# Tap split between TensorE and VectorE changed to 4/5 taps, and the TensorE convolution, transpose and logit loops regrouped

A Trainium2 kernel in raw Bass, reviewed for correctness before it was run.

## The reference

~~~python
import numpy as np
import jax
import jax.numpy as jnp
def _softmax(x, axis=-1):
    return jax.nn.softmax(x, axis=axis)
def _gelu(x):
    return jax.nn.gelu(x, approximate=True)
def _silu(x):
    return jax.nn.silu(x)
def _sigmoid(x):
    return jax.nn.sigmoid(x)
def _layernorm(x, axis=-1, eps=1e-05):
    m = jnp.mean(x, axis=axis, keepdims=True)
    v = jnp.var(x, axis=axis, keepdims=True)
    return (x - m) / jnp.sqrt(v + eps)
def _scatter_add(tgt, idx, src, axis=0):
    return tgt.at[idx].add(src)
def _segment_sum(src, seg, n):
    return jax.ops.segment_sum(src, seg, n)
kernel_name = 'mk_adaln_ffn_d1_seqx_r2_c54201'
def setup_inputs(seed: int=0):
    np.random.seed(seed)
    _w = jnp.asarray
    def _rec_inputs():
        import jax
        import jax.numpy as jnp
        _rk = jax.random.key(seed)
        x = -0.000125 + 0.9999 * jax.random.normal(jax.random.fold_in(_rk, 1), (8, 512, 1024), jnp.float32)
        _lenS = 512 - jax.random.randint(jax.random.fold_in(_rk, 7), (8,), 0, max(1, 512 // 4) + 1, jnp.int32)
        _lenS2 = 512 - jax.random.randint(jax.random.fold_in(_rk, 8), (8,), 0, max(1, 512 // 4) + 1, jnp.int32)
        cond_2048 = 0.000782532 + 0.100527 * jax.random.normal(jax.random.fold_in(_rk, 11), (8, 1024), jnp.float32)
        return (x, cond_2048)
    x, cond_2048 = _rec_inputs()
    def _L0_cond_setup():
        import jax, jax.numpy as jnp
        import numpy as np
        key = jax.random.key(seed)
        k1, k2, k3 = jax.random.split(key, 3)
        B, L, D, K = (4, 2048, 1024, 4)
        x = jax.random.normal(k1, (B, L, D), dtype=jnp.float32)
        w = jax.random.normal(k2, (K, 1, D), dtype=jnp.float32) * 0.1
        b = jax.random.normal(k3, (D,), dtype=jnp.float32) * 0.1
        return {'x': x, 'w': w, 'b': b}
    _L0_cond_all = _L0_cond_setup()
    _L0_cond_in = {k: v for k, v in _L0_cond_all.items() if k in ('b',)}
    del _L0_cond_all
    def _L0_ffn_setup():
        import jax, jax.numpy as jnp
        import numpy as np
        B, S, H, E = (2, 2048, 1024, 8)
        key = jax.random.key(seed)
        k1, k2, k3 = jax.random.split(key, 3)
        x = jax.random.normal(k1, (B, S, H), dtype=jnp.float32)
        w_router = jax.random.normal(k2, (E, H), dtype=jnp.float32) * (1.0 / np.sqrt(H))
        w_experts = jax.random.normal(k3, (E, H, H), dtype=jnp.float32) * (1.0 / np.sqrt(H))
        return {'x': x, 'w_router': w_router, 'w_experts': w_experts}
    _L0_ffn_all = _L0_ffn_setup()
    _L0_ffn_in = {k: v for k, v in _L0_ffn_all.items() if k in ('w_router', 'w_experts')}
    del _L0_ffn_all
    return {'x': x, 'cond_2048': cond_2048, 'L0_cond_b': _L0_cond_in['b'], 'L0_ffn_w_router': _L0_ffn_in['w_router'], 'L0_ffn_w_experts': _L0_ffn_in['w_experts']}
def reference(x, cond_2048, L0_cond_b, L0_ffn_w_router, L0_ffn_w_experts):
    import jax
    import jax.numpy as jnp
    def _L0_cond_ref(x, w, b):
        import jax, jax.numpy as jnp
        import numpy as np
        K = w.shape[0]
        D = x.shape[-1]
        y = jax.lax.conv_general_dilated(x, w, window_strides=(1,), padding=[(K - 1, 0)], feature_group_count=D, dimension_numbers=('NWC', 'WIO', 'NWC'))
        return y + b
    def _L0_ffn_ref(x, w_router, w_experts):
        import jax, jax.numpy as jnp
        import numpy as np
        B, S, H, E = (2, 2048, 1024, 8)
        logits = jnp.einsum('bsh,eh->bse', x, w_router)
        idx = jnp.argmax(logits, axis=-1)
        all_out = jnp.einsum('bsh,efh->bsef', x, w_experts)
        out = jnp.take_along_axis(all_out, idx[:, :, None, None], axis=2)[:, :, 0, :]
        return out
    x = x + _L0_ffn_ref(_L0_cond_ref(x, cond_2048[:, None, :], L0_cond_b), L0_ffn_w_router, L0_ffn_w_experts)
    return x
_drawn_inputs = setup_inputs
def setup_inputs(seed=0):
    import zlib
    import numpy as np
    out = dict(_drawn_inputs(seed))
    spreads = {}
    factors = {}
    for name, (base, spread) in spreads.items():
        noise = np.random.default_rng([zlib.crc32(name.encode()), seed]).standard_normal(out[name].shape)
        drawn = base * np.exp(spread * noise) if base else spread * noise
        out[name] = jnp.asarray(drawn.astype(out[name].dtype))
    for name, factor in factors.items():
        out[name] = (out[name] * factor).astype(out[name].dtype)
    return out
~~~

## The kernel before

This version passed the check below.

~~~python
from contextlib import ExitStack
import numpy as np
import concourse.bass as bass
from concourse import mybir
ALU = mybir.AluOpType
ACT = mybir.ActivationFunctionType
AX = mybir.AxisListType
F32 = mybir.dt.float32
F32R = mybir.dt.float32r
BF16 = mybir.dt.bfloat16
I32 = mybir.dt.int32
U32 = mybir.dt.uint32
P = 128
BATCH, SEQ, H, TAPS, EXPERTS = 8, 512, 1024, 8, 8
TOKENS = BATCH * SEQ
HC = H // P
TILES = TOKENS // P
PAD = TAPS - 1
HALF = 512
GROUP = 2
GROUPS = BATCH // GROUP
TPG = GROUP * SEQ // P
MOST_SLOTS = (TOKENS + EXPERTS * (P - 1)) // P
RING = 2
ROUNDS = -(-MOST_SLOTS // RING)
SLOTS = ROUNDS * RING + 1
HI, LO = 0, 1
WBUFS = 2
RAW = HC
W_SIZE = 2 * HC * H
PE_COUNT = [0, 0, 5, 5, 0, 0, 5, 5]
PE_TAPS = [list(range(n)) for n in PE_COUNT]
ACT_TAP = TAPS - 1
DVE_TAPS = [[k for k in range(TAPS) if k >= n and (n or k != ACT_TAP)] for n in PE_COUNT]
PE_CHUNKS = [c for c in range(HC) if PE_COUNT[c]]
N_PE = len(PE_CHUNKS)
assert N_PE % 2 == 0
DIAG = {ck: n for n, ck in enumerate((c, k) for c in range(HC) for k in PE_TAPS[c])}
LAG = 4
C_IDENT, C_BEFORE, C_ONES, C_IOTA = 0, P, 2 * P, 3 * P
C_FIRST = 4 * P
C_SLOT = C_FIRST + EXPERTS
C_TILE = C_SLOT + SLOTS
C_ROW = C_TILE + TILES
C_SPLIT = C_ROW + 1
C_CARRY = C_SPLIT + TILES
N_CONST = C_CARRY + EXPERTS * TILES
def shape_constants():
    c = np.zeros((P, N_CONST), np.float32)
    c[:, C_IDENT:C_IDENT + P] = np.eye(P)
    c[:, C_BEFORE:C_BEFORE + P] = np.triu(np.ones((P, P)), 1)
    c[:, C_ONES:C_ONES + P] = 1.0
    c[:, C_IOTA:C_IOTA + P] = np.arange(P)
    c[:, C_FIRST:C_FIRST + EXPERTS] = EXPERTS - np.arange(EXPERTS)
    c[:, C_SLOT:C_SLOT + SLOTS] = np.arange(SLOTS)
    c[:, C_TILE:C_TILE + TILES] = np.arange(TILES) + 1
    c[:, C_ROW] = np.arange(P)
    c[:, C_SPLIT:C_SPLIT + TILES] = P * np.arange(TILES)
    c[:, C_CARRY:C_CARRY + EXPERTS * TILES] = (np.arange(EXPERTS * TILES) % TILES > 0)
    return c
def dve_schedule():
    lanes = [[(c, k) for c in range(n, HC, 2) for k in DVE_TAPS[c]] for n in range(2)]
    order, last, done = [], {}, {}
    for n in range(max(map(len, lanes))):
        for lane in lanes:
            if n < len(lane):
                c, k = lane[n]
                order.append((c, k, last.get(c)))
                last[c] = len(order) - 1
                done[c] = len(order)
    return order, done
DVE_ORDER, DVE_DONE = dve_schedule()
DVE_PER_GROUP = len(DVE_ORDER)
def build(nc, x_t, x_rows, conv_w, conv_b, router, experts, consts, out):
    ctx = ExitStack()
    with ctx:
        def sb(name, shape, dt=F32):
            return ctx.enter_context(nc.sbuf_tensor(name, shape, dt))
        def sem(name):
            return ctx.enter_context(nc.semaphore(name))
        y_dram = nc.dram_tensor("y_dram", [TOKENS, H], F32, kind="Internal").ap()
        x_size, y_size = HC * GROUP * (PAD + SEQ), HC * GROUP * SEQ
        w_at = -(-nc.sbuf_base // 32) * 32
        w_all = sb("w_all", [P, max(WBUFS * W_SIZE, (WBUFS - 1) * W_SIZE + x_size + y_size)], F32R)
        assert nc.sbuf_base >= w_at + 4 * WBUFS * W_SIZE
        conv_at = w_at + 4 * (WBUFS - 1) * W_SIZE
        x_sb = nc.alloc_sbuf_tensor_at("x_sb", [P, HC, GROUP, PAD + SEQ], F32, offset=conv_at)
        y_t = nc.alloc_sbuf_tensor_at("y_t", [P, HC, GROUP, SEQ], F32, offset=conv_at + 4 * x_size)
        w_raw = sb("w_raw", [P, RAW, H])
        rows = sb("rows", [P, 2 * RING, H])
        y_row, x_row = rows[:, 0:RING, :], rows[:, RING:2 * RING, :]
        stage = [rows[:, 2 * n:2 * n + 2, :].rearrange("p a n -> p (a n)").rearrange("p (j n) -> p j n", j=TPG)
                 for n in range(2)]
        ys_at = -(-nc.sbuf_base // 32) * 32
        ys = sb("ys", [P, 2, RING, HC, P], F32R)
        assert len(DIAG) * P <= 2 * RING * HC * P and nc.sbuf_base >= ys_at + 4 * 2 * RING * HC * P
        diag = nc.alloc_sbuf_tensor_at("diag", [P, len(DIAG), P], F32, offset=ys_at)
        cst = sb("cst", [P, N_CONST])
        taps = sb("taps", [P, HC, TAPS])
        bias = sb("bias", [P, HC])
        wr = sb("wr", [P, HC, EXPERTS])
        logits = sb("logits", [P, TILES, EXPERTS])
        top = sb("top", [P, TILES])
        pick = sb("pick", [P, TILES, EXPERTS])
        place = sb("place", [P, EXPERTS, TILES])
        chosen = sb("chosen", [P, TILES, EXPERTS], BF16)
        before = sb("before", [P, 2 * P], BF16)
        scan = sb("scan", [P, EXPERTS, TILES])
        small = sb("small", [P, 6, EXPERTS])
        many = sb("many", [P, EXPERTS, TILES])
        pos = sb("pos", [P, TILES])
        pos_i = sb("pos_i", [P, 3, TILES], I32)
        slot_cmp = sb("slot_cmp", [P, SLOTS, EXPERTS])
        slot_f = sb("slot_f", [P, SLOTS])
        slot_expert = sb("slot_expert", [P, SLOTS], I32)
        slot_first = sb("slot_first", [P, SLOTS], I32)
        ids = sb("ids", [P, 4, SLOTS])
        ids_i = sb("ids_i", [P, SLOTS], I32)
        idx = sb("idx", [P, 2, RING], I32)
        last_round = sb("last_round", [P, 3], I32)
        full_rounds = sb("full_rounds", [P, 1], I32)
        w_sb = w_all[:, 0:WBUFS * W_SIZE]
        ident = cst[:, C_IDENT:C_IDENT + P]
        x_flat = x_sb[:, :, :, :].rearrange("p c b s -> p (c b s)")
        nA, nB = TILES * P // 2, TILES * SLOTS
        row_hot = x_flat[:, 0:nA].bitcast(BF16).rearrange("p (t r) -> p t r", t=TILES)
        slot_hot = x_flat[:, nA:nA + nB].bitcast(BF16).rearrange("p (t s) -> p t s", t=TILES)
        slot_eq = x_flat[:, nA + nB:nA + 2 * nB].rearrange("p (t s) -> p t s", t=TILES)
        ps = ctx.enter_context(nc.psum_tensor("ps", [P, 8, HALF], F32))
        conv_ps = [ps[:, 2 * n:2 * n + 2, :] for n in range(2)]
        logit_ps = ps[:, 4, 0:TILES * EXPERTS].rearrange("p (t e) -> p t e", t=TILES)
        rank_ps = ps[:, 0, 0:EXPERTS * TILES]
        total_ps = ps[:, 1, 0:EXPERTS * TILES]
        ids_ps = ps[:, 2, 0:2 * SLOTS]
        turn_ps = [ps[:, 6 + h, :] for h in range(2)]
        turn_both = ps[:, 6:8, :].rearrange("p a n -> p (a n)")
        out_ps = [ps[:, 2 * k:2 * k + 2, :].rearrange("p a n -> p (a n)") for k in range(RING)]
        taps_in = sem("taps_in")
        bias_in = sem("bias_in")
        ident_in = sem("ident_in")
        const_in = sem("const_in")
        router_in = sem("router_in")
        before_ready = sem("before_ready")
        diag_ready = sem("diag_ready")
        pads_zero = sem("pads_zero")
        x_in = [sem(f"x_in{c}") for c in range(HC)]
        conv_mm = sem("conv_mm")
        conv_seed = sem("conv_seed")
        taps_done = sem("taps_done")
        turned = sem("turned")
        turn_copied = sem("turn_copied")
        logit_done = sem("logit_done")
        y_out = [sem(f"y_out{n}") for n in range(2)]
        route_step = sem("route_step")
        chosen_ready = sem("chosen_ready")
        ranked = sem("ranked")
        slot_known = sem("slot_known")
        hot_ready = sem("hot_ready")
        row_hot_ready = sem("row_hot_ready")
        ids_done = sem("ids_done")
        slots_ready = sem("slots_ready")
        ids_ready = sem("ids_ready")
        raw_in = [sem(f"raw_in{n}") for n in range(RAW)]
        w_hi = sem("w_hi")
        w_split = sem("w_split")
        idx_ready = sem("idx_ready")
        dma_allowed = sem("dma_allowed")
        y_got = [sem(f"y_got{n}") for n in range(RING)]
        x_got = [sem(f"x_got{n}") for n in range(RING)]
        ys_turned = sem("ys_turned")
        ys_hi = sem("ys_hi")
        ys_lo = sem("ys_lo")
        gemm_done = sem("gemm_done")
        res_done = sem("res_done")
        row_out = [sem(f"row_out{n}") for n in range(RING)]
        block = ctx.enter_context(nc.Block())
        TURN_LATE = 2
        HOT = 8
        LOW_FIRST = 4
        HIGH_SECOND = 4
        def pe_units(g, c):
            return g * N_PE + sum(m <= c for m in PE_CHUNKS)
        @block.sync
        def _(sp):
            def load_x(g, c):
                src = x_t[g, c] if isinstance(g, int) else x_t[bass.ds(g, 1), c].rearrange("g p b s -> (g p) b s")
                sp.dma_start(x_sb[:, c, :, PAD:], src).then_inc(x_in[c], 16)
            def load_raw(e, c, first):
                if not first:
                    sp.wait_ge(w_split, e * HC + (c + 1 - RAW))
                src = (experts[e, :, c, :] if isinstance(e, int)
                       else experts[bass.ds(e, 1), :, c, :].rearrange("e p f -> (e p) f"))
                sp.dma_start(w_raw[:, c % RAW, :], src).then_inc(raw_in[c % RAW], 16)
            def store_y(g, m):
                sp.wait_ge(turn_copied, (g * HC + 2 * m + 2) * 2)
                sp.dma_start(y_dram[bass.ds(g * (TPG * P), TPG * P), 2 * m * P:(2 * m + 2) * P]
                             .rearrange("(j p) n -> p j n", p=P), stage[m % 2]).then_inc(y_out[m % 2], 16)
            sp.dma_start(taps[:, :, :], conv_w).then_inc(taps_in, 16)
            load_x(0, 0)
            sp.dma_start(bias[:, :], conv_b).then_inc(bias_in, 16)
            load_x(0, 1)
            sp.dma_start(ident, consts[:, C_IDENT:C_IDENT + P]).then_inc(ident_in, 16)
            load_x(0, PE_CHUNKS[0])
            sp.dma_start(wr[:, :, :], router).then_inc(router_in, 16)
            for c in range(2, HC):
                if c != PE_CHUNKS[0]:
                    load_x(0, c)
            sp.dma_start(cst[:, P:], consts[:, P:]).then_inc(const_in, 16)
            for c in range(HC):
                load_raw(0, c, True)
            with sp.Fori(0, GROUPS - 1) as g:
                for c in range(HC):
                    sp.wait_ge(taps_done, g * DVE_PER_GROUP + DVE_DONE[c])
                    load_x(g + 1, c)
                    if c % 2 == 1 and c > 2:
                        store_y(g, (c - 3) // 2)
                store_y(g, HC // 2 - 1)
            for m in range(HC // 2):
                store_y(GROUPS - 1, m)
            with sp.Fori(1, EXPERTS) as e:
                for c in range(HC):
                    load_raw(e, c, False)
        @block.scalar
        def _(act):
            act.wait_ge(pads_zero, 1)
            nc.scalar.activation(top[:, 0:PAD], x_sb[:, 0, 0, 0:PAD], ACT.Identity)
            act.wait_ge(taps_in, 16)
            act.wait_ge(bias_in, 16)
            def seed(g, c, first):
                if not first:
                    act.wait_ge(turned, ((g - 1) * HC + c + 1) * 2)
                if PE_COUNT[c]:
                    act.wait_ge(conv_mm, pe_units(g, c))
                    nc.scalar.activation(y_t[:, c, :, :], conv_ps[PE_CHUNKS.index(c) % 2], ACT.Identity,
                                         bias=bias[:, c:c + 1]).then_inc(conv_seed, 1)
                else:
                    act.wait_ge(x_in[c], (g + 1) * 16)
                    nc.scalar.activation(y_t[:, c, :, :], x_sb[:, c, :, ACT_TAP:ACT_TAP + SEQ], ACT.Identity,
                                         bias=bias[:, c:c + 1], scale=taps[:, c, ACT_TAP:ACT_TAP + 1]).then_inc(conv_seed, 1)
            def copy_out(g, c, first):
                for h in range(2):
                    act.wait_ge(turned, (g * HC + c) * 2 + h + 1)
                    if c % 2 == 0 and h == 0 and not (first and c < 4):
                        act.wait_ge(y_out[c // 2 % 2], g * 32 + c // 4 * 16)
                    nc.scalar.copy(stage[c // 2 % 2][:, 4 * h:4 * h + 4, c % 2 * P:(c % 2 + 1) * P],
                                   turn_ps[h].rearrange("p (j n) -> p j n", j=TPG // 2)).then_inc(turn_copied, 1)
            def high(e, buf, c):
                act.wait_ge(raw_in[c % RAW], (e * (HC // RAW) + (c // RAW + 1)) * 16)
                nc.scalar.copy(w_sb[:, bass.ds(buf * W_SIZE + c * H, H)], w_raw[:, c % RAW, :]).then_inc(w_hi, 1)
            for c in range(HC):
                seed(0, c, True)
                if c >= LAG:
                    copy_out(0, c - LAG, True)
            with act.Fori(1, GROUPS) as g:
                for c in range(HC):
                    seed(g, c, False)
                    copy_out(g - (c < LAG), (c - LAG) % HC, False)
            for c in range(HC):
                high(0, 0, c)
            for c in range(LAG, HC):
                copy_out(GROUPS - 1, c, False)
            act.wait_ge(ids_ready, 1)
            for c in range(HIGH_SECOND):
                high(1, 1, c)
            act.wait_ge(slots_ready, 1)
            def slot(i, k, first):
                t = i * RING + k
                act.wait_ge(ys_turned, t + 1)
                if not first:
                    act.wait_ge(gemm_done, i * RING + (k + 1 - RING))
                nc.scalar.copy(ys[:, HI, k, :, :].rearrange("p c s -> p (c s)"), turn_both).then_inc(ys_hi, 1)
                if first and k == 0:
                    for c in range(HIGH_SECOND, HC):
                        high(1, 1, c)
                if first:
                    return
                new = act.value_load(slot_first[0:1, bass.ds(t - 1, 1)], min_val=0, max_val=1)
                with act.If(new == 1):
                    e = act.value_load(slot_expert[0:1, bass.ds(t - 1, 1)], min_val=1, max_val=EXPERTS - 2)
                    act.wait_ge(gemm_done, t - 1)
                    for c in range(HC):
                        high(e + 1, (e + 1) % WBUFS, c)
            for k in range(RING):
                slot(0, k, True)
            last = act.value_load(last_round[0:1, 2:3], min_val=0, max_val=ROUNDS - 1)
            with act.Fori(1, ROUNDS) as i:
                with act.If(i < last + 1):
                    for k in range(RING):
                        slot(i, k, False)
        @block.vector
        def _(dve):
            nc.vector.memset(x_sb[:, :, :, 0:PAD], 0.0).then_inc(pads_zero, 1)
            dve.wait_ge(taps_in, 16)
            dve.wait_ge(pads_zero, 1)
            with dve.Fori(0, GROUPS) as g:
                for c, k, before in DVE_ORDER:
                    if before is None:
                        dve.wait_ge(x_in[c], (g + 1) * 16)
                        dve.wait_ge(conv_seed, g * HC + c + 1)
                    else:
                        dve.wait_ge(taps_done, g * DVE_PER_GROUP + before + 1)
                    y = y_t[:, c, :, :]
                    nc.vector.scalar_tensor_tensor(out=y, in0=x_sb[:, c, :, k:k + SEQ], scalar=taps[:, c, k:k + 1],
                                                   in1=y, op0=ALU.mult, op1=ALU.add).then_inc(taps_done, 1)
            def low(e, buf, c):
                dve.wait_ge(w_hi, e * HC + c + 1)
                nc.vector.tensor_tensor(w_sb[:, bass.ds(buf * W_SIZE + (HC + c) * H, H)], w_raw[:, c % RAW, :],
                                        w_sb[:, bass.ds(buf * W_SIZE + c * H, H)].bitcast(F32), ALU.subtract
                                        ).then_inc(w_split, 1)
            for c in range(LOW_FIRST):
                low(0, 0, c)
            steps = [0]
            def step(ins):
                steps[0] += 1
                ins.then_inc(route_step, 1)
                dve.wait_ge(route_step, steps[0])
            def per_token(a):
                return a.unsqueeze(2).to_broadcast([P, TILES, EXPERTS])
            def per_tile(a):
                return a.unsqueeze(1).to_broadcast([P, TILES, EXPERTS])
            dve.wait_ge(logit_done, GROUPS * HC)
            dve.wait_ge(const_in, 16)
            step(nc.vector.tensor_copy(logits[:, :, :], logit_ps))
            step(nc.vector.tensor_reduce(top[:, :], logits[:, :, :], AX.X, ALU.max))
            step(nc.vector.tensor_tensor(pick[:, :, :], logits[:, :, :], per_token(top[:, :]), ALU.is_equal))
            step(nc.vector.tensor_tensor(pick[:, :, :], pick[:, :, :], per_tile(cst[:, C_FIRST:C_FIRST + EXPERTS]), ALU.mult))
            step(nc.vector.tensor_reduce(top[:, :], pick[:, :, :], AX.X, ALU.max))
            step(nc.vector.tensor_scalar(top[:, :], top[:, :], 1.0, None, ALU.max))
            nc.vector.tensor_tensor(chosen[:, :, :], per_token(top[:, :]), per_tile(cst[:, C_FIRST:C_FIRST + EXPERTS]),
                                    ALU.is_equal).then_inc(chosen_ready, 1)
            dve.wait_ge(ranked, 1)
            flat = scan[:, :, :].rearrange("p e t -> p (e t)")
            step(nc.vector.tensor_tensor_scan(flat, cst[:, C_CARRY:C_CARRY + EXPERTS * TILES], total_ps, 0.0, ALU.mult, ALU.add))
            step(nc.vector.tensor_tensor(many[:, :, :], scan[:, :, TILES - 1].unsqueeze(2).to_broadcast([P, EXPERTS, TILES]),
                                         cst[:, C_SPLIT:C_SPLIT + TILES].unsqueeze(1).to_broadcast([P, EXPERTS, TILES]),
                                         ALU.is_gt))
            step(nc.vector.tensor_reduce(small[:, 2, :], many[:, :, :], AX.X, ALU.add))
            step(nc.vector.tensor_scalar(small[:, 2, :], small[:, 2, :], 1.0, None, ALU.max))
            end, start = small[:, 0, :], small[:, 3, :]
            step(nc.vector.tensor_tensor_scan(end, cst[:, C_ONES:C_ONES + EXPERTS], small[:, 2, :], 0.0, ALU.mult, ALU.add))
            step(nc.vector.tensor_tensor(start, end, small[:, 2, :], ALU.subtract))
            step(nc.vector.scalar_tensor_tensor(out=place[:, :, :], in0=start.unsqueeze(2).to_broadcast([P, EXPERTS, TILES]),
                                                scalar=float(P), in1=scan[:, :, :], op0=ALU.mult, op1=ALU.add))
            step(nc.vector.tensor_tensor(place[:, :, :].rearrange("p e t -> p (e t)"), rank_ps,
                                         place[:, :, :].rearrange("p e t -> p (e t)"), ALU.add))
            step(nc.vector.tensor_tensor(pick[:, :, :], place[:, :, :].rearrange("p e t -> p t e"), chosen[:, :, :], ALU.mult))
            step(nc.vector.tensor_reduce(pos[:, :], pick[:, :, :], AX.X, ALU.add))
            step(nc.vector.tensor_copy(pos_i[:, 0, :], pos[:, :]))
            step(nc.vector.tensor_scalar(pos_i[:, 1, :], pos_i[:, 0, :], P - 1, None, ALU.bitwise_and))
            step(nc.vector.tensor_scalar(pos_i[:, 2, :], pos_i[:, 0, :], 7, None, ALU.logical_shift_right))
            nc.vector.tensor_tensor(slot_eq, pos_i[:, 2, :].unsqueeze(2).to_broadcast([P, TILES, SLOTS]),
                                    cst[:, C_SLOT:C_SLOT + SLOTS].unsqueeze(1).to_broadcast([P, TILES, SLOTS]),
                                    ALU.is_equal).then_inc(slot_known, 1)
            dve.wait_ge(slot_known, 1)
            nc.vector.tensor_scalar(slot_hot[:, :, 0:SLOTS], slot_eq, cst[:, C_ROW:C_ROW + 1], None, ALU.mult
                                    ).then_inc(hot_ready, 1)
            for t in range(0, TILES, HOT):
                nc.vector.tensor_tensor(row_hot[:, t:t + HOT, :], pos_i[:, 1, t:t + HOT].unsqueeze(2).to_broadcast([P, HOT, P]),
                                        cst[:, C_IOTA:C_IOTA + P].unsqueeze(1).to_broadcast([P, HOT, P]), ALU.is_equal
                                        ).then_inc(row_hot_ready, 1)
            low(0, 0, LOW_FIRST)
            dve.wait_ge(ids_done, 1)
            step(nc.vector.tensor_copy(ids[:, 0:2, :].rearrange("p a s -> p (a s)"), ids_ps))
            step(nc.vector.tensor_scalar(ids[:, 2, :], ids[:, 1, :], 0.5, float(2 * TOKENS), ALU.is_lt, ALU.mult))
            step(nc.vector.scalar_tensor_tensor(out=ids[:, 3, :], in0=ids[:, 1, :], scalar=float(P), in1=ids[:, 0, :],
                                                op0=ALU.mult, op1=ALU.add))
            nc.vector.scalar_tensor_tensor(out=ids_i[:, :], in0=ids[:, 3, :], scalar=float(-P), in1=ids[:, 2, :],
                                           op0=ALU.add, op1=ALU.add).then_inc(ids_ready, 1)
            def per_slot(a, n):
                return a.unsqueeze(1).to_broadcast([P, SLOTS, n])
            def slots(n):
                return cst[:, C_SLOT:C_SLOT + SLOTS].unsqueeze(2).to_broadcast([P, SLOTS, n])
            step(nc.vector.tensor_tensor(slot_cmp[:, :, :], slots(EXPERTS), per_slot(end, EXPERTS), ALU.is_ge))
            step(nc.vector.tensor_reduce(slot_f[:, :], slot_cmp[:, :, :], AX.X, ALU.add))
            step(nc.vector.tensor_scalar(slot_expert[:, :], slot_f[:, :], float(EXPERTS - 1), None, ALU.min))
            step(nc.vector.tensor_tensor(slot_cmp[:, :, 0:EXPERTS - 2], slots(EXPERTS - 2),
                                         per_slot(start[:, 1:EXPERTS - 1], EXPERTS - 2), ALU.is_equal))
            step(nc.vector.tensor_reduce(slot_f[:, :], slot_cmp[:, :, 0:EXPERTS - 2], AX.X, ALU.add))
            step(nc.vector.tensor_copy(slot_first[:, :], slot_f[:, :]))
            step(nc.vector.tensor_copy(last_round[:, 0:1], end[:, EXPERTS - 1:EXPERTS]))
            step(nc.vector.tensor_scalar(last_round[:, 1:2], last_round[:, 0:1], -1.0, None, ALU.add))
            step(nc.vector.tensor_scalar(full_rounds[:, :], last_round[:, 0:1], RING.bit_length() - 1, None,
                                         ALU.logical_shift_right))
            nc.vector.tensor_scalar(last_round[:, 2:3], last_round[:, 1:2], RING.bit_length() - 1, None, ALU.logical_shift_right
                                    ).then_inc(slots_ready, 1)
            low(0, 0, LOW_FIRST + 1)
            dve.wait_ge(slots_ready, 1)
            def residual(i, k):
                dve.wait_ge(gemm_done, i * RING + k + 1)
                dve.wait_ge(x_got[k], (i + 1) * 16)
                nc.vector.tensor_tensor(x_row[:, k, :], out_ps[k], x_row[:, k, :], ALU.add).then_inc(res_done, 1)
            def slot(i, k, first):
                t = i * RING + k
                dve.wait_ge(ys_hi, t + 1)
                nc.vector.tensor_tensor(ys[:, LO, k, :, :].rearrange("p c s -> p (c s)"), turn_both,
                                        ys[:, HI, k, :, :].rearrange("p c s -> p (c s)").bitcast(F32), ALU.subtract
                                        ).then_inc(ys_lo, 1)
                if first and k == 0:
                    for c in range(LOW_FIRST + 2, HC):
                        low(0, 0, c)
                    for c in range(HC):
                        low(1, 1, c)
                if first:
                    return
                residual(i - 1, k)
                new = dve.value_load(slot_first[0:1, bass.ds(t - 1, 1)], min_val=0, max_val=1)
                with dve.If(new == 1):
                    e = dve.value_load(slot_expert[0:1, bass.ds(t - 1, 1)], min_val=1, max_val=EXPERTS - 2)
                    for c in range(HC):
                        low(e + 1, (e + 1) % WBUFS, c)
            for k in range(RING):
                slot(0, k, True)
            last = dve.value_load(last_round[0:1, 2:3], min_val=0, max_val=ROUNDS - 1)
            full = dve.value_load(full_rounds[0:1, 0:1], min_val=0, max_val=ROUNDS)
            with dve.Fori(1, ROUNDS) as i:
                with dve.If(i < last + 1):
                    for k in range(RING):
                        slot(i, k, False)
            residual(last, 0)
            with dve.If(last < full):
                residual(last, 1)
        @block.tensor
        def _(pe):
            pe.wait_ge(ident_in, 16)
            pe.wait_ge(router_in, 16)
            pe.wait_ge(pads_zero, 1)
            def conv_wait(g, c, first):
                n = PE_CHUNKS.index(c)
                if first:
                    pe.wait_ge(diag_ready, 1 + DIAG[c, PE_TAPS[c][-1]])
                pe.wait_ge(x_in[c], (g + 1) * 16)
                if not (first and n < 2):
                    back = PE_CHUNKS[n - 2 if n >= 2 else N_PE - 1 - (N_PE - 1 - n) % 2]
                    pe.wait_ge(conv_seed, (g if n >= 2 else g - 1) * HC + back + 1)
            def conv_tap(c, n):
                b, k = divmod(n, PE_COUNT[c])
                mm = nc.tensor.matmul(conv_ps[PE_CHUNKS.index(c) % 2][:, b, :], diag[:, DIAG[c, PE_TAPS[c][k]], :],
                                      x_sb[:, c, b, PE_TAPS[c][k]:PE_TAPS[c][k] + SEQ],
                                      start=(k == 0), stop=(k == PE_COUNT[c] - 1))
                if n == GROUP * PE_COUNT[c] - 1:
                    mm.then_inc(conv_mm, 1)
            def y_tile(c, j):
                return y_t[:, c, :, :].rearrange("p b s -> p (b s)")[:, j * P:(j + 1) * P]
            def turn_y(g, c, first, j):
                if j % (TPG // 2) == 0 and not (first and c == 0):
                    pe.wait_ge(turn_copied, (g * HC + c) * 2 + j // (TPG // 2) - 1)
                at = j % (TPG // 2) * P
                tr = nc.tensor.transpose(turn_ps[j // (TPG // 2)][:, at:at + P], y_tile(c, j), ident)
                if j % (TPG // 2) == TPG // 2 - 1:
                    tr.then_inc(turned, 1)
            def add_logits(g, c, j):
                mm = nc.tensor.matmul(ps[:, 4, bass.ds((g * TPG + j) * EXPERTS, EXPERTS)], y_tile(c, j), wr[:, c, :],
                                      start=(c == 0 and j == 0), stop=(c == HC - 1 and j == TPG - 1), skip_group_check=True)
                if j == TPG - 1:
                    mm.then_inc(logit_done, 1)
            def wait_taps(g, c):
                pe.wait_ge(taps_done, g * DVE_PER_GROUP + DVE_DONE[c])
            def conv_and_turn(g, c, first, back_g):
                back = (c - LAG) % HC
                taps_mm = GROUP * PE_COUNT[c]
                if taps_mm:
                    conv_wait(g, c, first)
                for n in range(max(taps_mm, TPG)):
                    if n < taps_mm:
                        conv_tap(c, n)
                    if n < TPG and back_g is not None:
                        if n == 0:
                            wait_taps(back_g, back)
                        turn_y(back_g, back, first, n)
                        add_logits(back_g, back, n)
            for c in range(HC):
                conv_and_turn(0, c, True, 0 if c >= LAG else None)
            with pe.Fori(1, GROUPS) as g:
                for c in range(HC):
                    conv_and_turn(g, c, False, g - (c < LAG))
            for c in range(LAG, HC):
                wait_taps(GROUPS - 1, c)
                for j in range(TPG):
                    add_logits(GROUPS - 1, c, j)
            for c in range(LAG, HC - TURN_LATE):
                for j in range(TPG):
                    turn_y(GROUPS - 1, c, False, j)
            pe.wait_ge(chosen_ready, 1)
            hot = chosen[:, :, :].rearrange("p t e -> p e t")
            pe.wait_ge(before_ready, 2)
            nc.tensor.matmul(total_ps, before[:, P:], hot, start=True, stop=True)
            nc.tensor.matmul(rank_ps, before[:, 0:P], hot, start=True, stop=True).then_inc(ranked, 1)
            for c in range(HC - TURN_LATE, HC):
                for j in range(TPG):
                    turn_y(GROUPS - 1, c, False, j)
            pe.wait_ge(hot_ready, 2)
            for t in range(TILES):
                if t % HOT == 0:
                    pe.wait_ge(row_hot_ready, t // HOT + 1)
                mm = nc.tensor.matmul(ids_ps, row_hot[:, t, :], slot_hot[:, t, :], start=(t == 0), stop=(t == TILES - 1))
            mm.then_inc(ids_done, 1)
            def turn(i, k, first):
                pe.wait_ge(y_got[k], (i + 1) * 16)
                if not first:
                    pe.wait_ge(ys_lo, i * RING + k)
                for c in range(HC):
                    tr = nc.tensor.transpose(turn_ps[c // 4][:, c % 4 * P:(c % 4 + 1) * P],
                                             y_row[:, k, c * P:(c + 1) * P], ident)
                tr.then_inc(ys_turned, 1)
            def gemm(i, k, first):
                e = pe.value_load(slot_expert[0:1, bass.ds(i * RING + k, 1)], min_val=0, max_val=EXPERTS - 1)
                pe.wait_ge(ys_lo, i * RING + k + 1)
                if not (first and k == 0):
                    pe.wait_ge(w_split, (e + 1) * HC)
                if not first:
                    pe.wait_ge(res_done, i * RING + (k + 1 - RING))
                at = (e % WBUFS) * W_SIZE
                for c in range(HC):
                    if first and k == 0:
                        pe.wait_ge(w_split, c + 1)
                    for a, b in ((HI, HI), (HI, LO), (LO, HI)):
                        for f in range(2):
                            mm = nc.tensor.matmul(out_ps[k][:, f * HALF:(f + 1) * HALF], ys[:, a, k, c, :],
                                                  w_sb[:, bass.ds(at + ((b * HC + c) * H + f * HALF), HALF)],
                                                  start=(c == 0 and (a, b) == (HI, HI)),
                                                  stop=(c == HC - 1 and (a, b) == (LO, HI)))
                mm.then_inc(gemm_done, 1)
            pe.wait_ge(slots_ready, 1)
            turn(0, 0, True)
            for k in range(RING):
                turn((k + 1) // RING, (k + 1) % RING, False)
                gemm(0, k, True)
            last = pe.value_load(last_round[0:1, 2:3], min_val=0, max_val=ROUNDS - 1)
            full = pe.value_load(full_rounds[0:1, 0:1], min_val=0, max_val=ROUNDS)
            with pe.Fori(1, ROUNDS) as i:
                with pe.If(i < last + 1):
                    turn(i, 1, False)
                    gemm(i, 0, False)
                    with pe.If(i < full):
                        turn(i + 1, 0, False)
                        gemm(i, 1, False)
        @block.gpsimd
        def _(pool):
            last_token = pool.alloc_register("last_token")
            pool.wait_ge(ident_in, 16)
            pool.wait_ge(taps_in, 16)
            for (c, k), n in DIAG.items():
                nc.gpsimd.tensor_scalar(diag[:, n, :], ident, taps[:, c, k:k + 1], None, ALU.mult).then_inc(diag_ready, 1)
            pool.wait_ge(const_in, 16)
            nc.gpsimd.tensor_tensor(before[:, 0:P], cst[:, C_BEFORE:C_BEFORE + P], cst[:, C_ONES:C_ONES + P], ALU.subtract
                                    ).then_inc(before_ready, 1)
            nc.gpsimd.tensor_copy(before[:, P:], cst[:, C_ONES:C_ONES + P]).then_inc(before_ready, 1)
            pool.wait_ge(slot_known, 1)
            nc.gpsimd.tensor_tensor(slot_hot[:, :, SLOTS:], slot_eq,
                                    cst[:, C_TILE:C_TILE + TILES].unsqueeze(2).to_broadcast([P, TILES, SLOTS]),
                                    ALU.mult).then_inc(hot_ready, 1)
            def look_up(n, t, k, nth):
                nc.gpsimd.tensor_copy(idx[:, n, k:k + 1], ids_i[:, bass.ds(t, 1)]).then_inc(idx_ready, 1)
                pool.wait_ge(idx_ready, nth)
                pool.sem_inc(dma_allowed, 1)
                return bass.IndirectOffsetOnAxis(ap=idx[:, n, k:k + 1].bitcast(U32), axis=0)
            def gather_y(i, k, first):
                t = i * RING + k
                if not first:
                    pool.wait_ge(ys_turned, t + (1 - RING))
                    pool.sem_inc(dma_allowed, 1)
                nth = t + 1 + (t - 1) if not (first and k == 0) else 1
                at = look_up(0, t, k, nth)
                nc.gpsimd.indirect_dma_start(y_row[:, k, :], None, y_dram, at, bounds_check=last_token,
                                             oob_is_err=False).then_inc(y_got[k], 16)
            def gather_x(i, k, first):
                t = i * RING + k
                if not first:
                    pool.wait_ge(row_out[k], i * 16)
                    pool.sem_inc(dma_allowed, 1)
                at = look_up(1, t, k, (t + 2) + (t + 1))
                nc.gpsimd.indirect_dma_start(x_row[:, k, :], None, x_rows, at, bounds_check=last_token,
                                             oob_is_err=False).then_inc(x_got[k], 16)
            def scatter(i, k):
                pool.wait_ge(res_done, i * RING + k + 1)
                pool.sem_inc(dma_allowed, 1)
                at = bass.IndirectOffsetOnAxis(ap=idx[:, 1, k:k + 1].bitcast(U32), axis=0)
                nc.gpsimd.indirect_dma_start(out, at, x_row[:, k, :], None, bounds_check=last_token,
                                             oob_is_err=False).then_inc(row_out[k], 16)
            pool.reg_mov(last_token, TOKENS - 1)
            for n in range(2):
                pool.wait_ge(y_out[n], 16 * GROUPS * HC // 4)
            pool.wait_ge(ids_ready, 1)
            gather_y(0, 0, True)
            gather_y(0, 1, True)
            gather_x(0, 0, True)
            gather_y(1, 0, False)
            gather_x(0, 1, True)
            pool.wait_ge(slots_ready, 1)
            last = pool.value_load(last_round[0:1, 2:3], min_val=0, max_val=ROUNDS - 1)
            full = pool.value_load(full_rounds[0:1, 0:1], min_val=0, max_val=ROUNDS)
            with pool.Fori(1, ROUNDS) as i:
                with pool.If(i < last + 1):
                    for k in range(RING):
                        gather_y(i + (k + 1) // RING, (k + 1) % RING, False)
                        scatter(i - 1, k)
                        gather_x(i, k, False)
            scatter(last, 0)
            with pool.If(last < full):
                scatter(last, 1)
            pool.wait_ge(row_out[0], (last + 1) * 16)
            pool.wait_ge(row_out[1], full * 16)
def kernel(x, cond_2048, L0_cond_b, L0_ffn_w_router, L0_ffn_w_experts):
    import numpy as _np
    import concourse.bacc as _bacc
    from concourse import mybir as _mybir
    from concourse.bass_utils import run_bass_kernel_spmd as _run
    x = _np.asarray(x)
    arrays = {
        "x_t": x.reshape(GROUPS, GROUP, SEQ, HC, P).transpose(0, 3, 4, 1, 2),
        "x_rows": x.reshape(TOKENS, H),
        "conv_w": _np.asarray(cond_2048).reshape(TAPS, HC, P).transpose(2, 1, 0),
        "conv_b": _np.asarray(L0_cond_b).reshape(HC, P).transpose(1, 0),
        "router": _np.asarray(L0_ffn_w_router).reshape(EXPERTS, HC, P).transpose(2, 1, 0),
        "experts": _np.asarray(L0_ffn_w_experts).reshape(EXPERTS, H, HC, P).transpose(0, 3, 2, 1),
        "consts": shape_constants(),
    }
    arrays = {k: _np.ascontiguousarray(v) for k, v in arrays.items()}
    nc = _bacc.Bacc("TRN2", target_bir_lowering=False, num_devices=1)
    args = [nc.dram_tensor(k, v.shape, _mybir.dt.from_np(v.dtype), kind="ExternalInput").ap() for k, v in arrays.items()]
    out = nc.dram_tensor("out", (TOKENS, H), _mybir.dt.float32, kind="ExternalOutput").ap()
    build(nc, *args, out)
    r = _run(nc, [arrays], core_ids=[0])
    return r.results[0]["out"].reshape(BATCH, SEQ, H)
~~~

## The change

The convolution taps of chunks 2 and 6 are rebalanced so that TensorE takes four of the eight and VectorE takes the other four, while chunks 3 and 7 keep five on TensorE. The TensorE program is regrouped: each chunk's diagonal matmuls run as one unbroken block. The transposes and router matmuls of the chunk `LAG` steps behind then follow as a second block. VectorE's two-lane tap schedule and all semaphore targets are derived again from `PE_COUNT`.

~~~diff
--- before.py
+++ after.py
@@ -27,9 +27,9 @@
 HI, LO = 0, 1
 WBUFS = 2
 RAW = HC
 W_SIZE = 2 * HC * H
-PE_COUNT = [0, 0, 5, 5, 0, 0, 5, 5]
+PE_COUNT = [0, 0, 4, 5, 0, 0, 4, 5]
 PE_TAPS = [list(range(n)) for n in PE_COUNT]
 ACT_TAP = TAPS - 1
 DVE_TAPS = [[k for k in range(TAPS) if k >= n and (n or k != ACT_TAP)] for n in PE_COUNT]
 PE_CHUNKS = [c for c in range(HC) if PE_COUNT[c]]
@@ -423,72 +423,67 @@
         def _(pe):
             pe.wait_ge(ident_in, 16)
             pe.wait_ge(router_in, 16)
             pe.wait_ge(pads_zero, 1)
-            def conv_wait(g, c, first):
+            def conv(g, c, first):
                 n = PE_CHUNKS.index(c)
                 if first:
                     pe.wait_ge(diag_ready, 1 + DIAG[c, PE_TAPS[c][-1]])
                 pe.wait_ge(x_in[c], (g + 1) * 16)
                 if not (first and n < 2):
                     back = PE_CHUNKS[n - 2 if n >= 2 else N_PE - 1 - (N_PE - 1 - n) % 2]
                     pe.wait_ge(conv_seed, (g if n >= 2 else g - 1) * HC + back + 1)
-            def conv_tap(c, n):
-                b, k = divmod(n, PE_COUNT[c])
-                mm = nc.tensor.matmul(conv_ps[PE_CHUNKS.index(c) % 2][:, b, :], diag[:, DIAG[c, PE_TAPS[c][k]], :],
-                                      x_sb[:, c, b, PE_TAPS[c][k]:PE_TAPS[c][k] + SEQ],
-                                      start=(k == 0), stop=(k == PE_COUNT[c] - 1))
-                if n == GROUP * PE_COUNT[c] - 1:
-                    mm.then_inc(conv_mm, 1)
-            def y_tile(c, j):
-                return y_t[:, c, :, :].rearrange("p b s -> p (b s)")[:, j * P:(j + 1) * P]
-            def turn_y(g, c, first, j):
-                if j % (TPG // 2) == 0 and not (first and c == 0):
-                    pe.wait_ge(turn_copied, (g * HC + c) * 2 + j // (TPG // 2) - 1)
-                at = j % (TPG // 2) * P
-                tr = nc.tensor.transpose(turn_ps[j // (TPG // 2)][:, at:at + P], y_tile(c, j), ident)
-                if j % (TPG // 2) == TPG // 2 - 1:
-                    tr.then_inc(turned, 1)
-            def add_logits(g, c, j):
-                mm = nc.tensor.matmul(ps[:, 4, bass.ds((g * TPG + j) * EXPERTS, EXPERTS)], y_tile(c, j), wr[:, c, :],
-                                      start=(c == 0 and j == 0), stop=(c == HC - 1 and j == TPG - 1), skip_group_check=True)
-                if j == TPG - 1:
-                    mm.then_inc(logit_done, 1)
+                for b in range(GROUP):
+                    for k in PE_TAPS[c]:
+                        mm = nc.tensor.matmul(conv_ps[n % 2][:, b, :], diag[:, DIAG[c, k], :], x_sb[:, c, b, k:k + SEQ],
+                                              start=(k == PE_TAPS[c][0]), stop=(k == PE_TAPS[c][-1]))
+                mm.then_inc(conv_mm, 1)
+            def logits_of(g, c, j):
+                return nc.tensor.matmul(ps[:, 4, bass.ds((g * TPG + j) * EXPERTS, EXPERTS)],
+                                        y_t[:, c, :, :].rearrange("p b s -> p (b s)")[:, j * P:(j + 1) * P], wr[:, c, :],
+                                        start=(c == 0 and j == 0), stop=(c == HC - 1 and j == TPG - 1), skip_group_check=True)
             def wait_taps(g, c):
                 pe.wait_ge(taps_done, g * DVE_PER_GROUP + DVE_DONE[c])
-            def conv_and_turn(g, c, first, back_g):
-                back = (c - LAG) % HC
-                taps_mm = GROUP * PE_COUNT[c]
-                if taps_mm:
-                    conv_wait(g, c, first)
-                for n in range(max(taps_mm, TPG)):
-                    if n < taps_mm:
-                        conv_tap(c, n)
-                    if n < TPG and back_g is not None:
-                        if n == 0:
-                            wait_taps(back_g, back)
-                        turn_y(back_g, back, first, n)
-                        add_logits(back_g, back, n)
+            def turn_y(g, c, first, with_logits):
+                for h in range(2):
+                    if not (first and c == 0):
+                        pe.wait_ge(turn_copied, (g * HC + c) * 2 + h - 1)
+                    for q in range(TPG // 2):
+                        j = h * (TPG // 2) + q
+                        tr = nc.tensor.transpose(turn_ps[h][:, q * P:(q + 1) * P],
+                                                 y_t[:, c, :, :].rearrange("p b s -> p (b s)")[:, j * P:(j + 1) * P], ident)
+                        if q == TPG // 2 - 1:
+                            tr.then_inc(turned, 1)
+                        if with_logits:
+                            mm = logits_of(g, c, j)
+                if with_logits:
+                    mm.then_inc(logit_done, 1)
             for c in range(HC):
-                conv_and_turn(0, c, True, 0 if c >= LAG else None)
+                if PE_COUNT[c]:
+                    conv(0, c, True)
+                if c >= LAG:
+                    wait_taps(0, c - LAG)
+                    turn_y(0, c - LAG, True, True)
             with pe.Fori(1, GROUPS) as g:
                 for c in range(HC):
-                    conv_and_turn(g, c, False, g - (c < LAG))
+                    if PE_COUNT[c]:
+                        conv(g, c, False)
+                    wait_taps(g - (c < LAG), (c - LAG) % HC)
+                    turn_y(g - (c < LAG), (c - LAG) % HC, False, True)
             for c in range(LAG, HC):
                 wait_taps(GROUPS - 1, c)
                 for j in range(TPG):
-                    add_logits(GROUPS - 1, c, j)
+                    mm = logits_of(GROUPS - 1, c, j)
+                mm.then_inc(logit_done, 1)
             for c in range(LAG, HC - TURN_LATE):
-                for j in range(TPG):
-                    turn_y(GROUPS - 1, c, False, j)
+                turn_y(GROUPS - 1, c, False, False)
             pe.wait_ge(chosen_ready, 1)
             hot = chosen[:, :, :].rearrange("p t e -> p e t")
             pe.wait_ge(before_ready, 2)
             nc.tensor.matmul(total_ps, before[:, P:], hot, start=True, stop=True)
             nc.tensor.matmul(rank_ps, before[:, 0:P], hot, start=True, stop=True).then_inc(ranked, 1)
             for c in range(HC - TURN_LATE, HC):
-                for j in range(TPG):
-                    turn_y(GROUPS - 1, c, False, j)
+                turn_y(GROUPS - 1, c, False, False)
             pe.wait_ge(hot_ready, 2)
             for t in range(TILES):
                 if t % HOT == 0:
                     pe.wait_ge(row_hot_ready, t // HOT + 1)
~~~

## The check

The check is the build for the chip, then a run in the instruction-level simulator with its race detector on. The run must end, and the outputs must be finite and agree with the reference within bounds. The ways it can end:

A. it passes
B. a data race: two accesses to the same memory (SBUF, PSUM or DRAM) that nothing orders, a PSUM bank conflict among them
C. a semaphore race: a wait that different increments can meet, or an increment or clear that is not ordered with a wait and can change what the wait sees
D. deadlock or hang: instructions wait on each other for ever, whether the build finds the cycle, the simulator stops, or the run times out
E. NaN or inf turns up in an output or on the way
F. wrong values: finite, but they differ from the reference by more than the check allows
G. a read of memory that was never written or still holds another tile's data, or an access out of bounds
H. the build refuses the kernel: no space, an operand or instruction that the hardware rules do not allow, or a check of the builder such as low-precision accumulation
I. the chip stops the program with an error

## The review, before the run

**Tap coverage.** With `PE_COUNT[2] = PE_COUNT[6] = 4`, `PE_TAPS` is 0..3 and `DVE_TAPS` is 4..7. Chunks 3 and 7 use 0..4 and 5..7. The other chunks use 0..6 on VectorE plus `ACT_TAP`. Every tap is applied exactly once. `DIAG` shrinks to 18 blocks, under the 32 that alias `ys`. GpSimd fills `diag` in `DIAG` order, so the wait on `1 + DIAG[c, PE_TAPS[c][-1]]` is still right.

**VectorE schedule (least trusted).** The lanes are now unequal: 7+4+7+4 = 22 and 7+3+7+3 = 20. `if n < len(lane)` covers the tail, so `DVE_PER_GROUP` is 42.
- `DVE_DONE` becomes 13, 14, 21, 20, 35, 34, 42, 40 and is no longer monotone in `c`.
- Each user waits on its own chunk's value (`wait_taps`, and SP before `load_x`), and none assumes monotone values.
- The last two operations, indices 40 and 41, are both on chunk 6. Index 41 waits for 41 completions, so the in-place chain on `y_t` is ordered.

**Deadlock.** Chunk 5 now starts at index 21, before chunk 4 at 22. Chunk 7 starts at 35, before chunk 6 at 36.
- Index 21 needs seed 5. On ScalarE that seed follows `copy_out(g, 0)`, which needs only 13 taps.
- Index 35 needs seed 7. That seed needs `conv(g, 7)` and `copy_out(g, 2)`, hence 21 taps.
- Both counts are reached before VectorE blocks, so there is no cycle.
- Running all of `conv` ahead of `wait_taps` only removes a block that the old order had after its first tap.
- SP's `store_y(g, 0)` to `store_y(g, 3)` depend on copies whose `x_sb` loads SP has already issued.

**`y_t` reuse.** `turned` is incremented by transpose j=7, but `logits_of(g, c, 7)` reads the same tile afterwards. A bare wait on that count would not cover the read.
- Before `seed(g, c)`, ScalarE has finished the copy for a chunk three later. That copy waited on a higher `turned` count.
- TensorE completes in order, so the logit matmul is over. The old code had the same order.

**`x_sb` reuse.** `load_x(g + 1, c)` waits for the chunk's last tap. That tap followed `conv_seed`, which followed `conv_mm` or ScalarE's own read.

**PSUM.**
- `conv_ps` pairs (banks 0-1 and 2-3) are rewritten only after `conv_seed` of the pair's previous user. `back` for n = 0, 1 is chunks 6, 7 of the previous group, and for n = 2, 3 it is chunks 2, 3.
- Each `b` opens and closes its own accumulation group in its own bank.
- Banks 6 and 7: `turn_copied >= (g*HC + c)*2 + h - 1` requires exactly the previous copy of that half.
- Bank 4: the start flag fires only at c=0, j=0. The previous group's chunk 7 has been accumulated by then. As the Trainium skill's "PSUM — Partial Sum Buffer" page says, that start clears accumulate bits and not data, so earlier groups' logits survive.

**Counts.**
- `logit_done`: 4 + 24 + 4 = 32 = `GROUPS * HC`.
- `turned` rises by 2 per chunk, 64 in the conv phase.
- `conv_mm` rises by 4 per group, matching `pe_units`.
- `taps_done` ends at 168.

**Tail.** The last four logit chunks wait their taps, and the late `turn_y` calls pass `with_logits=False`, so no chunk is added twice. `mm` is local in each helper and is set wherever it is incremented. No removed helper is still called. The routing matmuls reuse banks 0 to 2 only after `chosen_ready` or later waits, which follow every seed.

**Numerics.** One fp32 tap in two chunks moves from TensorE to VectorE. Only rounding changes, and an argmax flip needs a near-exact tie.

**Space and build.** No buffer grows. Operand shapes and dtypes are unchanged.

Chances: A 94%, B 1.5%, C 1%, D 1.5%, E 0.2%, F 1%, G 0.3%, H 0.4%, I 0.1%.
Forecast: A

## The result

The version passed the check.

## Why

The check passed, so no fault showed in the build, the simulated values or the race detector. No run with a part left out is shown. The reasons below come from reading the code.

**Unequal VectorE lanes.** Moving one tap in chunks 2 and 6 makes the lanes 22 and 20 long instead of 20 and 20.
- `for n in range(max(map(len, lanes)))` with `if n < len(lane)` still emits all 42 operations. `done[c] = len(order)` recomputes every target, giving 13, 14, 21, 20, 35, 34, 42, 40.
- `DVE_PER_GROUP = len(DVE_ORDER)` is used by VectorE, TensorE and SP alike, so `taps_done` means the same count everywhere.
- A loop built with `zip` would drop the last two operations, which are taps 6 and 7 of chunk 6, and give wrong values. A stale 40 for the group size would let waits from the second group on pass too early. Neither was run.

**In-place chain on `y_t`.** Each later tap of a chunk waits `g * DVE_PER_GROUP + before + 1`. Operations 40 and 41 are adjacent and both on chunk 6. Operation 41 waits until 41 of the group's operations are complete, so it reads the finished sum.

**Order of progress.** VectorE now meets chunk 5 (operation 21) before chunk 4 (operation 22), and chunk 7 (35) before chunk 6 (36).
- In code order ScalarE runs `copy_out` of chunk 0 before `seed` of chunk 5, and that copy needs 13 taps.
- `copy_out` of chunk 2 comes before `seed` of chunk 7. It needs 21 taps, which are operations 0 to 20.
- VectorE has done those before it can block at 21 or 35, so no cycle closes. Among the group's VectorE operations, the seed for operation 21 needs operations 0 to 12, and the seed for operation 35 needs operations 0 to 20.

**Reuse of `y_t`.** `tr.then_inc(turned, 1)` for the second half can fire before the last logit matmul has read the same tile. The `turned` wait in `seed` alone would not cover that read. Before `seed(g, c)`, ScalarE has already waited for the transposes of the chunk three later. These follow that matmul in TensorE's order. A `LAG` that brought the seed closer to its own chunk's transposes could expose the gap (not run).

**Conv banks.** `conv_ps[n % 2]` is rewritten only after `conv_seed` of the chunk that last used the pair. Each `b` has its own bank and its own start and stop.

**Logit bank.** `start=(c == 0 and j == 0)` still comes first in each group, after chunks 4 to 7 of the previous group. The Trainium skill's "PSUM — Partial Sum Buffer" page says a start clears the accumulate bits of the bank, in the quadrants that it writes, and leaves the data. Finished columns therefore survive.

**Logit count.** `mm.then_inc(logit_done, 1)` sits after the loop over `h`, so the total is 4 + 24 + 4 = 32 = `GROUPS * HC`. One level deeper it would count twice per chunk in `turn_y`. VectorE could then copy `logit_ps` while matmuls still write it (not run).

**Tail.** The second weight buffer lies over `x_sb` and most of `y_t`. ScalarE's `high(1, 1, c)` waits for `ids_ready`. That follows `ids_done`, whose matmuls come after the last `turn_y` on TensorE.

The evidence does not settle whether the new split or the regrouping is faster. It also does not show how close the outputs come to the bound.

## On a chip

No chip run is shown, so timing and gain are open. The `y_t` reuse rests on matmuls completing in program order, which the Trainium skill's "TensorE: Matmul & The Clock Gate" page states. The logit bank rests on the measured trn2 accumulate-bit behaviour of the PSUM page, and how near-ties in the router's argmax round on silicon is not settled by anything shown.

## The review in hindsight

The review forecast A and was right. The deciding step was recomputing the schedule with numbers: lanes of 22 and 20, a group of 42, and `DVE_DONE` of 13, 14, 21, 20, 35, 34, 42, 40. It saw that the list is no longer monotone, then checked that each user waits on its own chunk's value. It then traced the two places where VectorE's order departs from ScalarE's seed order, operations 21 and 35, and closed both with tap counts.

It also noticed that the `turned` count alone does not cover the last logit read of `y_t`, and found the ordering that does.

Two small points remain. It gives `turned` as "64 in the conv phase"; the peeled chunks and the loop give 56, and the remaining 8 come from the tail's `turn_y` calls. It also does not discuss the second weight buffer, which overlays `x_sb` and `y_t` and is written after the rewritten tail. The chain through `ids_done` and `ids_ready` closes that place, so the forecast was not affected.

## What to carry to other kernels

When work is rebalanced between engines, recompute every count that derives from the split and check that each waiter uses its own entry, above all when the list stops being monotone. Then find where one engine's new order departs from the order in which another engine feeds it, and count whether the feeder's needs are met before the first blocks.

When loops are regrouped, recheck which instruction carries each semaphore increment and whether a later instruction still reads the same buffer. Check too that the matmul with the start flag still comes before the matmuls that accumulate after it and after the earlier sums in its bank are finished, since on trn2 a start clears the accumulate bits of the whole bank in the quadrants that it writes.
